# A change to a kernel

A Trainium2 kernel in Tile for eight cores. Each change is traced through the code before it is run; then its result is given, and at the end why.

## The reference

~~~python
import numpy as np
import jax
import jax.numpy as jnp
def _softmax(x, axis=-1):
    return jax.nn.softmax(x, axis=axis)
def _gelu(x):
    return jax.nn.gelu(x, approximate=True)
def _silu(x):
    return jax.nn.silu(x)
def _sigmoid(x):
    return jax.nn.sigmoid(x)
def _layernorm(x, axis=-1, eps=1e-5):
    m = jnp.mean(x, axis=axis, keepdims=True)
    v = jnp.var(x, axis=axis, keepdims=True)
    return (x - m) / jnp.sqrt(v + eps)
def _scatter_add(tgt, idx, src, axis=0):
    return tgt.at[idx].add(src)
def _segment_sum(src, seg, n):
    return jax.ops.segment_sum(src, seg, n)
kernel_name = 'mk_conv_preact_d1_conv_nchw256_61aab5'
def setup_float32(seed: int = 0):
    np.random.seed(seed)
    _w = jnp.asarray
    def _rec_inputs():
        import jax
        import jax.numpy as jnp
        _gk = jax.random.key(0)
        x = -0.0002928 + 1 * jax.random.normal(jax.random.fold_in(_gk, 1), (4, 256, 64, 64), jnp.float32)
        return x
    x = _rec_inputs()
    def _L0_conv_setup():
        import jax, jax.numpy as jnp
        import numpy as np
        B, C, H, W = (4, 256, 64, 64)
        CQ = C // 4
        key = jax.random.key(0)
        k1, k2, k3, k4, k5 = jax.random.split(key, 5)
        x = jax.random.normal(k1, (B, C, H, W), dtype=jnp.float32)
        Wq = jax.random.normal(k2, (CQ, C), dtype=jnp.float32) * (1.0 / np.sqrt(C))
        Wk = jax.random.normal(k3, (CQ, C), dtype=jnp.float32) * (1.0 / np.sqrt(C))
        Wv = jax.random.normal(k4, (C, C), dtype=jnp.float32) * (1.0 / np.sqrt(C))
        gamma = jax.random.normal(k5, (1,), dtype=jnp.float32)
        return {'x': x, 'Wq': Wq, 'Wk': Wk, 'Wv': Wv, 'gamma': gamma}
    _L0_conv_all = _L0_conv_setup()
    _L0_conv_in = {k: v for k, v in _L0_conv_all.items() if k in ('Wq', 'Wk', 'Wv', 'gamma', )}
    del _L0_conv_all
    return {
        "x": x,
        "L0_conv_Wq": _L0_conv_in["Wq"],
        "L0_conv_Wk": _L0_conv_in["Wk"],
        "L0_conv_Wv": _L0_conv_in["Wv"],
        "L0_conv_gamma": _L0_conv_in["gamma"],
    }
def reference_float32(x, L0_conv_Wq, L0_conv_Wk, L0_conv_Wv, L0_conv_gamma):
    import jax
    import jax.numpy as jnp
    def _L0_conv_ref(x, Wq, Wk, Wv, gamma):
        import jax, jax.numpy as jnp
        import numpy as np
        B, C, H, W = (4, 256, 64, 64)
        CQ = C // 4
        size = x.shape
        xf = x.reshape(size[0], size[1], -1)
        f = jnp.einsum('qc,bcn->bqn', Wq, xf)
        g = jnp.einsum('qc,bcn->bqn', Wk, xf)
        h = jnp.einsum('vc,bcn->bvn', Wv, xf)
        scores = jnp.einsum('bqn,bqm->bnm', f, g)
        beta = jax.nn.softmax(scores, axis=1)
        o = jnp.einsum('bvn,bnm->bvm', h, beta)
        out = gamma[0] * o + xf
        return out.reshape(size)
    def _gn(v, G=32, eps=1e-5):
        B_, C_, H_, W_ = v.shape
        g = v.reshape(B_, G, C_ // G, H_, W_)
        m = jnp.mean(g, axis=(2, 3, 4), keepdims=True)
        s = jnp.var(g, axis=(2, 3, 4), keepdims=True)
        return ((g - m) / jnp.sqrt(s + eps)).reshape(v.shape)
    def _ln_c(v, eps=1e-6):
        m = jnp.mean(v, axis=1, keepdims=True)
        s = jnp.var(v, axis=1, keepdims=True)
        return (v - m) / jnp.sqrt(s + eps)
    def _ln_t(v, eps=1e-5):
        m = jnp.mean(v, axis=-1, keepdims=True)
        s = jnp.var(v, axis=-1, keepdims=True)
        return (v - m) / jnp.sqrt(s + eps)
    def _to_tokens(v):
        B_, C_, H_, W_ = v.shape
        return v.reshape(B_, C_, H_ * W_).transpose(0, 2, 1)
    def _from_tokens(t, like):
        B_, C_, H_, W_ = like.shape
        return t.transpose(0, 2, 1).reshape(B_, C_, H_, W_)
    x = x + _L0_conv_ref(_gn(x), L0_conv_Wq, L0_conv_Wk, L0_conv_Wv, L0_conv_gamma)
    return x
_drawn_inputs = setup_float32
def setup_float32(seed=0):
    import zlib
    import numpy as np
    out = dict(_drawn_inputs(seed))
    spreads = {}
    factors = {}
    for name, (base, spread) in spreads.items():
        noise = np.random.default_rng([zlib.crc32(name.encode()), seed]).standard_normal(out[name].shape)
        drawn = base * np.exp(spread * noise) if base else spread * noise
        out[name] = jnp.asarray(drawn.astype(out[name].dtype))
    for name, factor in factors.items():
        out[name] = (out[name] * factor).astype(out[name].dtype)
    return out
def setup_inputs():
    return {k: jnp.asarray(v).astype(jnp.bfloat16) for k, v in setup_float32(0).items()}
def reference(**inputs):
    out = reference_float32(**{k: v.astype(jnp.float32) for k, v in inputs.items()})
    return jax.tree.map(lambda v: v.astype(jnp.bfloat16), out)
~~~

## The kernel

This version passes the check below.

~~~python
import concourse.bass as bass
from concourse import mybir
from concourse.libnrt import PhysicalAddress, get_dma_mask_from_physical, logical_to_physical_core_id
from concourse.kernels.custom_comms.mesh import tile_mesh_allgather_device
from concourse.masks import make_identity
BF16 = mybir.dt.bfloat16
F32 = mybir.dt.float32
ACTF = mybir.ActivationFunctionType
ALU = mybir.AluOpType
ET = mybir.EngineType
C, N, CQ, HALF, W = 256, 4096, 64, 2048, 256
NCH = N // 128
NBLK = HALF // W
NQ = NCH // 4
SHIFT = -30.0
NBN = 5
GROUP = [list(range(8))]
DSCALE, DLIMIT = 2.0 ** -40, 2.0 ** 60
def input_shard_spec():
    return {"x": (("core_a", "core_b"), None, None, None)}
def kernel(tc, ins, outs):
    nc = tc.nc
    x = ins["x"]
    out = outs[0]
    xf = x.rearrange("o (k p) h w -> (o p) k (h w)", p=128)
    outv = out.rearrange("b (k p) h w -> b p k (h w)", p=128)
    with (
        tc.sbuf_pool(name="big", bufs=1) as big,
        tc.sbuf_pool(name="pp", bufs=3) as ppool,
        tc.sbuf_pool(name="work", bufs=2) as work,
        tc.sbuf_pool(name="rdp", bufs=3) as rdp,
        tc.psum_pool(name="ps", bufs=1) as ps,
    ):
        recv = [big.tile([128, 7, 2, W], BF16, name=f"recv{b}") for b in range(NBLK - 1)]
        outt = [big.tile([128, 2, W], BF16, name=f"outt{b}") for b in range(NBLK - 1)]
        recl = [big.tile([128, 7, W], BF16, name=f"recl{t}") for t in range(2)]
        outl = [big.tile([128, W], BF16, name=f"outl{t}") for t in range(2)]
        xs = big.tile([128, 2, N], BF16, name="xs")
        xm = big.tile([128, 2, HALF], BF16, name="xm")
        tres = big.tile([128, 2, HALF], F32, name="tres")
        xT = big.tile([128, NCH, 2, 130], BF16, name="xT")
        f2 = big.tile([128, NCH // 2, 128], BF16, name="f2")
        wv32 = big.tile([128, 2, C], F32, name="wv32")
        g2 = big.tile([128, 512], BF16, name="g2")
        gt = big.tile([128, 3, W], BF16, name="gt")
        gx = big.tile([128, 3, W], BF16, name="gx")
        wqk = big.tile([128, C], BF16, name="wqk")
        wv = big.tile([128, 2, C], BF16, name="wv")
        w32 = big.tile([128, 2, 4, CQ], BF16, name="w32")
        wb = big.tile([128, 2, 4, CQ], BF16, name="wb")
        wvb = big.tile([128, 2, C], BF16, name="wvb")
        ident = big.tile([128, 128], BF16, name="ident")
        ones = big.tile([128, 512], BF16, name="ones")
        bd = big.tile([128, 16, 8], F32, name="bd")
        gam = big.tile([128, 1], BF16, name="gam")
        junk = [big.tile([128, 128], F32, name=f"junk{k}") for k in range(2)]
        st = big.tile([128, 2, NBN, 6], F32, name="st")
        mv = big.tile([128, 2, 2], F32, name="mv")
        e2b = big.tile([128, 2, 2], F32, name="e2b")
        nb = big.tile([128, 2], F32, name="nb")
        chk = big.tile([128, NBLK], F32, name="chk")
        okj = big.tile([128, NBLK], F32, name="okj")
        okc = big.tile([128, 1], F32, name="okc")
        every = big.tile([128, 8, 1], F32, name="every")
        ones32 = big.tile([128, 1], F32, name="ones32")
        fsum = big.tile([1, 1], F32, name="fsum")
        bad = big.tile([1, 1], mybir.dt.int32, name="bad")
        e2 = big.tile([128, 2, 2], F32, name="e2")
        gsb = big.tile([128, 2, 2], F32, name="gsb")
        m2 = big.tile([128, 2], F32, name="m2")
        vg = big.tile([128, 2], F32, name="vg")
        a = big.tile([128, 2], F32, name="a")
        ga = big.tile([128, 2], F32, name="ga")
        a1 = big.tile([128, 2], F32, name="a1")
        bb = big.tile([128, 2], F32, name="bb")
        nm = big.tile([128, 2, 3], BF16, name="nm")
        nhalf = big.tile([128, 2], F32, name="nhalf")
        bias = big.tile([128, 2], F32, name="bias")
        cst = big.tile([128, 2], F32, name="cst")
        for q in range(8):
            nc.sync.dma_start(out=xs[:, :, q * 512:(q + 1) * 512], in_=xf[:, :, q * 512:(q + 1) * 512])
            if q == 1:
                nc.scalar.dma_start(out=wqk[0:CQ, :], in_=ins["L0_conv_Wq"][:, :])
                nc.scalar.dma_start(out=wqk[CQ:128, :], in_=ins["L0_conv_Wk"][:, :])
        pid = nc.sync.partition_id()
        moff = nc.sync.snap((pid % 2) * HALF)
        nc.sync.dma_start(out=xm[:, :, 0:512], in_=xf[:, :, bass.ds(moff, 512)])
        nc.sync.dma_start(out=wv[:], in_=ins["L0_conv_Wv"].rearrange("(t p) c -> p t c", p=128))
        nc.sync.dma_start(out=gam[:], in_=ins["L0_conv_gamma"].rearrange("(o g) -> o g", o=1).to_broadcast([128, 1]))
        nc.sync.dma_start(out=xm[:, :, 512:HALF], in_=xf[:, :, bass.ds(moff + 512, HALF - 512)])
        nc.vector.memset(ones[:], 1.0)
        make_identity(nc, ident[:])
        nc.vector.memset(xT[:, :, :, 128:129], 1.0)
        nc.gpsimd.memset(bd[:], 1.0 / (8 * N))
        nc.gpsimd.affine_select(out=bd[:], in_=bd[:], compare_op=ALU.is_ge, fill=0.0, base=0,
                                pattern=[[-8, 16], [0, 8]], channel_multiplier=1)
        nc.gpsimd.affine_select(out=bd[:], in_=bd[:], compare_op=ALU.is_ge, fill=0.0, base=7,
                                pattern=[[8, 16], [0, 8]], channel_multiplier=-1)
        nc.gpsimd.memset(nhalf[:], -0.5)
        nc.gpsimd.memset(ones32[:], 1.0)
        with tc.manual_schedule(engines={ET.PE, ET.Activation, ET.DVE}):
            wu_n = [0]
            def warm(n, bank=7):
                wu_n[0] += 1
                wu = ps.tile([128, 512], F32, name=f"wu{wu_n[0]}", offset=bank * 2048)
                for i in range(n):
                    nc.tensor.matmul(wu[:], ones[:, 0:128], ones[:], start=True, stop=True)
            warm(5)
            G = [ps.tile([128, 129], F32, name=f"G{k}", offset=(4 + k) * 2048) for k in range(2)]
            def gram(q):
                for i in range(4):
                    for k in range(2):
                        ch = 4 * q + i
                        nc.tensor.matmul(G[k][:], xT[:, ch, k, 0:128], xT[:, ch, k, 0:129],
                                         start=(ch == 4 * NBN), stop=(ch == NCH - 1))
            def transposes(q, bank):
                tx = ps.tile([128, 4, 2, 128], BF16, name=f"tx{q}", offset=bank * 2048)
                for i in range(4):
                    for k in range(2):
                        ch = 4 * q + i
                        nc.tensor.transpose(tx[:, i, k, :], xs[:, k, ch * 128:(ch + 1) * 128], ident[:])
                return tx
            def xt_evac(q, tx, i0, i1, eng):
                (nc.scalar.copy if eng == "a" else nc.vector.tensor_copy)(xT[:, 4 * q + i0:4 * q + i1, :, 0:128], tx[:, i0:i1, :, :])
            def stats(q):
                for k in range(2):
                    nc.vector.bn_stats(st[:, k, q, :], xs[:, k, q * 512:(q + 1) * 512])
            def halves(q, b0, b1):
                tx = [ps.tile([128, 2, 2, 128], BF16, name=f"tx{q}_{h}", offset=bk * 2048) for h, bk in enumerate((b0, b1))]
                for i in range(4):
                    for k in range(2):
                        ch = 4 * q + i
                        nc.tensor.transpose(tx[i // 2][:, i % 2, k, :], xs[:, k, ch * 128:(ch + 1) * 128], ident[:])
                nc.scalar.copy(xT[:, 4 * q:4 * q + 2, :, 0:128], tx[0][:])
                nc.vector.tensor_copy(xT[:, 4 * q + 2:4 * q + 4, :, 0:128], tx[1][:])
            for q in range(NBN):
                stats(q)
            tx0 = transposes(0, 0)
            xt_evac(0, tx0, 0, 4, "a")
            tx1 = transposes(1, 1)
            xt_evac(1, tx1, 0, 4, "a")
            tx2 = transposes(2, 2)
            tw = ps.tile([128, 2, 128], BF16, name="tw", offset=6 * 2048)
            for k in range(2):
                nc.tensor.transpose(tw[:, k, :], wqk[:, k * 128:(k + 1) * 128], ident[:])
            for k in range(2):
                nc.scalar.copy(w32[:, k, :, :].rearrange("p (h d) c -> p h d c", d=2),
                               tw[:, k, :].rearrange("p (h o c) -> p h o c", h=2, o=1).to_broadcast([128, 2, 2, CQ]))
            xt_evac(2, tx2, 0, 4, "a")
            tx3 = transposes(3, 3)
            tx4 = transposes(4, 7)
            tx5 = transposes(5, 0)
            xt_evac(5, tx5, 0, 4, "a")
            tx6 = transposes(6, 1)
            xt_evac(6, tx6, 0, 4, "a")
            gram(5)
            cnt = 512.0 * NBN
            for k in range(2):
                nc.vector.bn_aggr(mv[:, k, :], st[:, k, :, :])
            nc.vector.tensor_mul(e2b[:, :, 1], mv[:, :, 0], mv[:, :, 0])
            nc.vector.tensor_scalar(e2b[:, :, 0], mv[:, :, 0], cnt, None, ALU.mult)
            nc.vector.tensor_add(e2b[:, :, 1], e2b[:, :, 1], mv[:, :, 1])
            nc.vector.tensor_scalar(nb[:], mv[:, :, 0], -cnt / N, None, ALU.mult)
            nc.vector.tensor_scalar(e2b[:, :, 1], e2b[:, :, 1], cnt, None, ALU.mult)
            halves(7, 0, 2)
            gram(6)
            gram(7)
            gs = ps.tile([128, 2, 2], F32, name="gs", offset=6 * 2048)
            nc.tensor.matmul(gs[:], bd[:].rearrange("p g e -> p (g e)"), e2b[:], start=True, stop=False)
            tv = ps.tile([128, 2, 2, 128], BF16, name="tv", offset=0)
            for k in range(2):
                nc.scalar.copy(e2[:, 1 - k, 0:1], G[1 - k][:, 128:129])
                nc.vector.scalar_tensor_tensor(junk[k][:], G[k][:, 0:128], 1.0, ident[:], ALU.mult, ALU.mult, accum_out=e2[:, k, 1:2])
            xt_evac(3, tx3, 0, 4, "a")
            xt_evac(4, tx4, 0, 4, "a")
            nc.tensor.matmul(gs[:], bd[:].rearrange("p g e -> p (g e)"), e2[:], start=False, stop=True)
            for k in range(2):
                for t in range(2):
                    nc.tensor.transpose(tv[:, k, t, :], wv[:, t, k * 128:(k + 1) * 128], ident[:])
            nc.scalar.copy(wv32[:], tv[:].rearrange("p k t c -> p k (t c)"))
            warm(6, 1)
            nc.vector.tensor_copy(gsb[:], gs[:])
            nc.vector.tensor_mul(m2[:], gsb[:, :, 0], gsb[:, :, 0])
            nc.vector.scalar_tensor_tensor(vg[:], gsb[:, :, 1], 1e-5, m2[:], ALU.add, ALU.subtract)
            nc.gpsimd.tensor_tensor(a[:], vg[:], nhalf[:], ALU.pow)
            mg = gsb[:, :, 0]
            nc.vector.tensor_scalar(nm[:, :, 0], mg, -1.0, None, ALU.mult)
            nc.vector.scalar_tensor_tensor(nm[:, :, 2], e2[:, :, 0], -1.0 / N, nb[:], ALU.mult, ALU.add)
            nc.vector.scalar_tensor_tensor(nm[:, :, 1], mg, -1.0, nm[:, :, 0], ALU.mult, ALU.subtract)
            for h in range(2):
                for k in range(2):
                    nc.vector.tensor_scalar(wb[:, k, 2 * h:2 * h + 2, :], w32[:, k, 2 * h:2 * h + 2, :], a[:, k:k + 1], None, ALU.mult)
            pj_n = [0]
            def pjtile():
                bank = (4, 5, 6, 7, 5, 4, 6, 6, 7)[pj_n[0]]
                pj_n[0] += 1
                return ps.tile([128, 512], F32, name=f"pj{pj_n[0]}", offset=bank * 2048)
            def mm_f(grp, pj=None, r0=0, r1=4):
                pj = pjtile() if pj is None else pj
                xg = [xs[:, k, grp * 1024:(grp + 1) * 1024].rearrange("p (r j c) -> p r j c", j=2, c=128) for k in range(2)]
                for k in range(2):
                    for j in range(2):
                        nc.tensor.matmul(pj[64 * j:64 * j + 64, r0 * 128:r1 * 128], wb[:, k, j, :], xg[k][:, r0:r1, j, :],
                                         start=(k == 0), stop=(k == 1), skip_group_check=True)
                return pj
            def mm_g(c0, c1, pj):
                for k in range(2):
                    for j in range(2):
                        nc.tensor.matmul(pj[64 * j:64 * j + 64, c0:c1], wb[:, k, 2 + j, :], xm[:, k, c0:c1],
                                         start=(k == 0), stop=(k == 1), skip_group_check=True)
            def proj_g(i0, i1):
                pj = pjtile()
                for i in range(i0, i1):
                    for k in range(2):
                        for j in range(2):
                            c0 = (2 * i + 2 + j) * W
                            nc.tensor.matmul(pj[64 * j:64 * j + 64, (i - i0) * W:(i - i0 + 1) * W], wb[:, k, 2 + j, :], xm[:, k, c0:c0 + W],
                                             start=(k == 0), stop=(k == 1), skip_group_check=True)
                evac(gt[:, i0:i1, :].rearrange("p i m -> p (i m)"), pj[:, 0:(i1 - i0) * W], bias[:, 1:2], "v")
                for j in range(2):
                    nc.sync.dma_start(out=gx[64 * j:64 * j + 64, i0:i1, :], in_=gt[64 - 64 * j:128 - 64 * j, i0:i1, :])
            def g_cols(j, b, c0=0, c1=W):
                if b < 2:
                    return g2[64 * j:64 * j + 64, b * W + c0:b * W + c1]
                src = gt if b % 2 == j else gx
                return src[64 * j:64 * j + 64, b // 2 - 1, c0:c1]
            def mm_bias(w, cols):
                for j in range(2):
                    terms = [(k, c) for c in cols for k in range(2)]
                    for n, (k, c) in enumerate(terms):
                        nc.tensor.matmul(bp[64 * j:64 * j + 64, w:w + 1], wb[:, k, 2 * w + j, :], nm[:, k, c:c + 1],
                                         start=(n == 0), stop=(n == len(terms) - 1), skip_group_check=True)
            def evac(dst, src, b, eng):
                if eng == "a":
                    nc.scalar.activation(dst, src, ACTF.Identity, bias=b)
                else:
                    nc.vector.tensor_scalar(dst, src, b, None, ALU.add)
            def f_cols(grp, lo=0, hi=4):
                return f2[:, 4 * grp + lo:4 * grp + hi, :].rearrange("p r c -> p (r c)")
            def proj_f(grp, eng):
                evac(f_cols(grp), mm_f(grp)[:], bias[:, 0:1], eng)
            bp = ps.tile([128, 2], F32, name="bp", offset=3 * 2048)
            mm_bias(0, (2,))
            pf = mm_f(0, r1=2)
            nc.vector.tensor_copy(bias[:, 0:1], bp[:, 0:1])
            mm_bias(1, (0, 1))
            pg = pjtile()
            mm_g(0, W, pg)
            nc.vector.tensor_copy(bias[:, 1:2], bp[:, 1:2])
            evac(f_cols(0, 0, 2), pf[:, 0:256], bias[:, 0:1], "a")
            evac(g2[:, 0:W], pg[:, 0:W], bias[:, 1:2], "v")
            pf1 = mm_f(0, pjtile(), r0=2)
            evac(f_cols(0, 2, 4), pf1[:, 256:512], bias[:, 0:1], "a")
            pf2 = mm_f(1)
            def vconst1():
                nc.vector.tensor_scalar(ga[:], a[:], gam[:, 0:1], None, ALU.mult)
                nc.vector.tensor_scalar(a1[:], a[:], 1.0, None, ALU.add)
                nc.vector.scalar_tensor_tensor(bb[:], mg, -1.0, a[:], ALU.mult, ALU.mult)
                for k in range(2):
                    nc.vector.tensor_scalar(wvb[:, k, :], wv32[:, k, :], ga[:, k:k + 1], None, ALU.mult)
            def vconst2():
                cp = ps.tile([128, 2, 2], F32, name="cp", offset=7 * 2048)
                for t in range(2):
                    for k in range(2):
                        nc.tensor.matmul(cp[:, t, :], wvb[:, k, t * 128:(t + 1) * 128], nm[:, k, 0:2], start=(k == 0), stop=(k == 1))
                nc.vector.tensor_add(cst[:], cp[:, :, 0], bb[:])
                nc.vector.tensor_add(cst[:], cp[:, :, 1], cst[:])
                for k in range(2):
                    nc.gpsimd.tensor_scalar(tres[:, k, :], xm[:, k, :], a1[:, k:k + 1], cst[:, k:k + 1], ALU.mult, ALU.add)
            steps = [(b, q) for b in range(NBLK) for q in range(NQ)]
            ptile = {}
            accs = {}
            tree = {}
            def scores(s):
                b, q = steps[s]
                S = ps.tile([128, 2, 2, W], F32, name=f"S{s}", offset=(s % 2) * 4096)
                for i in range(2):
                    for j in range(2):
                        ch = 4 * q + 2 * i + j
                        nc.tensor.matmul(S[:, j, i, :], f2[64 * j:64 * j + 64, ch // 2, :],
                                         g_cols(j, b), start=True, stop=True)
                if s % 2 == 0:
                    ptile[s // 2] = ppool.tile([128, 2, 2, 2, W], BF16, name="P")
                nc.scalar.activation(ptile[s // 2][:, s % 2, :, :, :], S[:], ACTF.Exp, bias=SHIFT)
            def sums(s):
                b, q = steps[s]
                if q % 2 == 0 or (b == NBLK - 1 and q == NQ - 1):
                    return
                P = ptile[s // 2]
                u = work.tile([128, 2, 2, W], BF16, name="u1", bufs=3)
                nc.vector.tensor_add(u[:], P[:, 0, :, :, :], P[:, 1, :, :, :])
                if b == NBLK - 1:
                    tree[("l", q // 2)] = u
                    if q == 5:
                        l2 = work.tile([128, 2, 2, W], BF16, name="u2")
                        nc.vector.tensor_add(l2[:], tree[("l", 0)][:], tree[("l", 1)][:])
                        l3 = work.tile([128, 2, 2, W], BF16, name="u3")
                        nc.vector.tensor_add(l3[:], l2[:], u[:])
                        l4 = work.tile([128, 2, W], BF16, name="u4")
                        nc.vector.tensor_add(l4[:], l3[:, 0, :, :], l3[:, 1, :, :])
                        tree["last"] = l4
                        for fn in late:
                            fn()
                    return
                if q % 4 == 1:
                    tree[1] = u
                else:
                    u2 = work.tile([128, 2, 2, W], BF16, name="u2")
                    nc.vector.tensor_add(u2[:], tree[1][:], u[:])
                    if q == 3:
                        tree[2] = u2
                    else:
                        tree[("u4", b)] = fold(tree[2], u2)
            def fold(p, r):
                u3 = work.tile([128, 2, 2, W], BF16, name="u3")
                nc.vector.tensor_add(u3[:], p[:], r[:])
                u4 = work.tile([128, 2, W], BF16, name="u4")
                nc.vector.tensor_add(u4[:], u3[:, 0, :, :], u3[:, 1, :, :])
                u5 = work.tile([128, W], BF16, name="u5")
                nc.vector.tensor_add(u5[:], u4[:, 0, :], u4[:, 1, :])
                return u5
            def pv(s):
                b, q = steps[s]
                if q == 0:
                    accs[b] = [ps.tile([128, 2, W], F32, name=f"acc{b}_{j}", offset=(4 + 2 * (b % 2) + j) * 2048)
                               for j in range(2)]
                P = ptile[s // 2]
                for jj in range(2):
                    for i in range(2):
                        ch = 4 * q + 2 * i + jj
                        for k in range(2):
                            for j in range(2):
                                nc.tensor.matmul(accs[b][j][:, k, :], xT[64 * j:64 * j + 64, ch, k, 0:128],
                                                 P[64 * j:64 * j + 64, s % 2, jj, i, :],
                                                 start=(ch == 0 and k == 0), stop=(ch == NCH - 1), skip_group_check=True)
            def check(b, d, rd):
                j = work.tile([128, W], F32, name="cj")
                nc.vector.scalar_tensor_tensor(j[:, 0:d.shape[1]], d, DSCALE, rd, ALU.mult, ALU.add, accum_out=chk[:, b:b + 1])
            def epilogue1(b):
                ysb = work.tile([128, 2, W], F32, name="ysb")
                nc.scalar.copy(ysb[:], accs[b][1][:])
                y = rdp.tile([128, 2, W], BF16, name="y")
                nc.vector.tensor_add(y[:], accs[b][0][:], ysb[:])
                return y
            late = []
            def denominator(b):
                base = 4 + 2 * (b % 2)
                u5 = tree[("u4", b)]
                rj = [ps.tile([128, W], F32, name=f"rep{b}_{j}", offset=(base + j) * 2048) for j in range(2)]
                for j in range(2):
                    nc.tensor.matmul(rj[j][:], ones[64 * j:64 * j + 64, 0:128], u5[64 * j:64 * j + 64, :], start=True, stop=True)
                r1 = work.tile([128, W], F32, name="r1")
                nc.scalar.copy(r1[:], rj[1][:])
                d = work.tile([128, W], F32, name="d")
                nc.vector.tensor_add(d[:], rj[0][:], r1[:])
                rd = rdp.tile([128, 1, W], F32, name="rd")
                nc.vector.reciprocal(rd[:, 0, :], d[:])
                if b == NBLK - 2:
                    late.append(lambda: check(b, d[:], rd[:, 0, :]))
                else:
                    check(b, d[:], rd[:, 0, :])
                rds[b] = rd
            def output(bs):
                base = 4 + 2 * (bs[-1] % 2)
                for i, b in enumerate(bs):
                    o = ps.tile([128, 2, W], F32, name=f"o{b}", offset=(base + i) * 2048)
                    for t in range(2):
                        for k in range(2):
                            nc.tensor.matmul(o[:, t, :], wvb[:, k, t * 128:(t + 1) * 128], pend[b][:, k, :],
                                             start=(k == 0), stop=(k == 1))
                    om = work.tile([128, 2, W], F32, name="om")
                    nc.vector.tensor_tensor(om[:], o[:], rds[b][:].to_broadcast([128, 2, W]), ALU.mult)
                    def add(b=b, om=om):
                        nc.vector.tensor_add(outt[b][:], om[:], tres[:, :, b * W:(b + 1) * W])
                    late.append(add) if b == NBLK - 2 else add()
            def last_denominator(b):
                P = ptile[(len(steps) - 1) // 2]
                parts = [tree["last"][:, i, :] for i in range(2)]
                parts += [P[:, e, jj, i, :] for e in range(2) for jj in range(2) for i in range(2)]
                dT = ps.tile([128, 2], F32, name="dT", offset=4 * 2048)
                for mt in range(2):
                    for n, p in enumerate(parts):
                        nc.tensor.matmul(dT[:, mt:mt + 1], p[:, mt * 128:(mt + 1) * 128], ones[:, 0:1],
                                         start=(n == 0), stop=(n == len(parts) - 1))
                rd = work.tile([128, 2], F32, name="rdT")
                nc.vector.reciprocal(rd[:], dT[:])
                dhi = work.tile([128, 2], BF16, name="dhi")
                nc.vector.tensor_copy(dhi[:], rd[:])
                dlo = work.tile([128, 2], F32, name="dlo")
                nc.vector.tensor_sub(dlo[:], rd[:], dhi[:])
                diag = work.tile([128, 2, 2, 128], BF16, name="diag")
                for mt in range(2):
                    nc.vector.tensor_scalar(diag[:, 0, mt, :], ident[:], rd[:, mt:mt + 1], None, ALU.mult)
                for mt in range(2):
                    nc.vector.tensor_scalar(diag[:, 1, mt, :], ident[:], dlo[:, mt:mt + 1], None, ALU.mult)
                def safe():
                    check(b, dT[:], rd[:])
                    nc.vector.tensor_scalar(okj[:], chk[:], DLIMIT, None, ALU.is_lt, ALU.add, accum_out=okc[:])
                return diag, safe
            def last_epilogue(b, diag, safe):
                yj = [work.tile([128, 2, W], BF16, name=f"yl{j}") for j in range(2)]
                o = [ps.tile([128, W], F32, name=f"ol{t}", offset=t * 2048) for t in range(2)]
                rr = ps.tile([128, 2, 128], F32, name="rr", offset=5 * 2048)
                for h in range(2):
                    nc.tensor.matmul(rr[:], ones[:, 0:128], diag[:, h, :, :], start=(h == 0), stop=(h == 1))
                for k in range(2):
                    nc.vector.tensor_copy(yj[0][:, k, :], accs[b][0][:, k, :])
                    nc.scalar.copy(yj[1][:, k, :], accs[b][1][:, k, :])
                safe()
                rd = work.tile([128, W], F32, name="rdl")
                nc.scalar.copy(rd[:], rr[:].rearrange("p t m -> p (t m)"))
                for t in range(2):
                    for n, (k, j) in enumerate(((0, 0), (0, 1), (1, 1), (1, 0))):
                        nc.tensor.matmul(o[t][:], wvb[:, k, t * 128:(t + 1) * 128], yj[j][:, k, :], start=(n == 0), stop=(n == 3))
                for t in range(2):
                    om = work.tile([128, W], F32, name="oml")
                    nc.vector.tensor_tensor(om[:], o[t][:], rd[:], ALU.mult)
                    nc.vector.tensor_add(outl[t][:], om[:], tres[:, t, b * W:(b + 1) * W])
            pend = {}
            rds = {}
            ns = len(steps)
            scores(0)
            scores(1)
            evac(f_cols(1), pf2[:], bias[:, 0:1], "v")
            pg = pjtile()
            mm_g(W, 512, pg)
            evac(g2[:, W:512], pg[:, W:512], bias[:, 1:2], "v")
            proj_f(2, "v")
            proj_f(3, "v")
            issued = 2
            for s in range(ns):
                b, q = steps[s]
                while issued < min(s + 3, ns):
                    scores(issued)
                    issued += 1
                sums(s)
                if s == ns - 1:
                    rd_last = last_denominator(b)
                pv(s)
                if b == 0 and q == 3:
                    vconst1()
                if b == 0 and q == 4:
                    vconst2()
                    proj_g(0, 2)
                    proj_g(2, 3)
                if b > 0 and q == 1:
                    denominator(b - 1)
                if b == NBLK - 1 and q == 2:
                    output([b - 1])
                if b > 0 and b % 2 == 0 and q == 3:
                    output([b - 2, b - 1])
                if q == NQ - 1 and b < NBLK - 1:
                    pend[b] = epilogue1(b)
            last_epilogue(NBLK - 1, *rd_last)
        pieces = [(recv[b][:], outt[b][:], lambda r, b=b: recv[b][:, r, :, :], (0, 1), b) for b in range(NBLK - 1)]
        pieces += [(recl[t][:], outl[t][:], lambda r, t=t: recl[t][:, r, :], (t,), NBLK - 1) for t in range(2)]
        with tc.collective(replica_groups=GROUP, sems=len(pieces) + 1,
                           shared_outs=[p[0] for p in pieces] + [every[:]]) as cc:
            def gather(part, first):
                for arm in tc.SwitchCoreId([ET.Pool, ET.SP], n=256):
                    par = arm.node_id_4 & 1
                    rank = arm.logical % 8
                    base = arm.logical - rank
                    tgt = logical_to_physical_core_id(base, par, trn_type="TRN2")
                    pa = PhysicalAddress.from_phys(tgt)
                    if not rank and first:
                        cc.wait_entry_barrier(synchronizes=[p[0] for p in pieces])
                    def own_store(src, kk, b):
                        cols = slice(b * W, (b + 1) * W)
                        own = outv[0, :, :, cols] if len(kk) == 2 else outv[0, :, kk[0], cols]
                        nc.sync.dma_start(out=own, in_=src)
                    if not rank and not first:
                        for i in part:
                            own_store(pieces[i][1], pieces[i][3], pieces[i][4])
                    for i in part:
                        rall, src, slot, kk, b = pieces[i]
                        if rank:
                            mask = get_dma_mask_from_physical(int(arm) % 128, tgt)
                            cc.remote_dma(slot(rank - 1), src, remote_sem=cc.sems[i],
                                          pid=pa.pnc, routing_id=arm.pa.rid, dma_engine_mask=mask)
                            continue
                        tot = 0
                        for r in range(1, 8):
                            sp = logical_to_physical_core_id(base + r, par, trn_type="TRN2")
                            tot += bin(get_dma_mask_from_physical(sp, tgt)).count("1")
                        if first:
                            own_store(src, kk, b)
                        cc.wait_inc(cc.sems[i], tot, acquire=[rall])
                        for k in kk:
                            got = rall[:, :, k, :] if len(kk) == 2 else rall
                            for h in (1, 0):
                                m0 = h * HALF + b * W
                                nc.sync.dma_start(out=outv[1 - h:4, :, k, m0:m0 + W].rearrange("b p m -> p b m"),
                                                  in_=got[:, 1 - h::2, :])
            gather(range(0, NBLK - 1), True)
            inc = cc.remote_dma_broadcast_einops(every[:], okc[:], remote_sem=cc.sems[len(pieces)], repeat="R p f -> S p R f")
            gather(range(NBLK - 1, NBLK + 1), False)
            cc.wait_inc(cc.sems[len(pieces)], inc, acquire=[every[:]])
        fl = ps.tile([1, 8], F32, name="fl", offset=3 * 2048)
        nc.tensor.matmul(fl[:], ones32[:], every[:].rearrange("p r f -> p (r f)"), start=True, stop=True)
        nc.vector.tensor_reduce(fsum[:], fl[:], mybir.AxisListType.X, ALU.add)
        nc.vector.tensor_scalar(bad[:], fsum[:], 8.0 * 128 * NBLK - 0.5, None, ALU.is_lt)
        any_bad = nc.values_load(bad[0:1, 0:1], min_val=0, max_val=1)
        with tc.If(any_bad > 0):
            with tc.sbuf_pool(name="slow", bufs=1) as slow:
                for b in range(NBLK):
                    cols = slice(b * W, (b + 1) * W)
                    neg = slow.tile([128, 2, 2, 128], BF16, name="neg")
                    for mt in range(2):
                        mx = slow.tile([128, 8], F32, name="mx")
                        for grp in range(4):
                            for j in range(2):
                                ST = ps.tile([128, 512], F32, name=f"ST{grp}{j}{mt}{b}", offset=(grp % 2 * 2 + j) * 2048)
                                nc.tensor.matmul(ST[:], g_cols(j, b, mt * 128, (mt + 1) * 128),
                                                 f2[64 * j:64 * j + 64, 4 * grp:4 * grp + 4, :].rearrange("p r c -> p (r c)"),
                                                 start=True, stop=True)
                                nc.vector.tensor_reduce(mx[:, 2 * grp + j:2 * grp + j + 1], ST[:], mybir.AxisListType.X, ALU.max)
                        top = slow.tile([128, 1], F32, name="top")
                        nc.vector.tensor_reduce(top[:], mx[:], mybir.AxisListType.X, ALU.max)
                        thi = slow.tile([128, 1], BF16, name="thi")
                        nc.vector.tensor_scalar(thi[:], top[:], -1.0, None, ALU.mult)
                        nhi = slow.tile([128, 1], F32, name="nhi")
                        nc.vector.tensor_copy(nhi[:], thi[:])
                        nlo = slow.tile([128, 1], F32, name="nlo")
                        nc.vector.scalar_tensor_tensor(nlo[:], top[:], -1.0, nhi[:], ALU.mult, ALU.subtract)
                        nc.vector.tensor_scalar(neg[:, 0, mt, :], ident[:], nhi[:], None, ALU.mult)
                        nc.vector.tensor_scalar(neg[:, 1, mt, :], ident[:], nlo[:], None, ALU.mult)
                    ya = [ps.tile([128, W], F32, name=f"ya{k}{b}", offset=(4 + k) * 2048) for k in range(2)]
                    da = ps.tile([128, W], F32, name=f"da{b}", offset=6 * 2048)
                    for ch in range(NCH):
                        j = ch % 2
                        first, last = ch == 0, ch == NCH - 1
                        S = ps.tile([128, W], F32, name=f"Sx{ch}{b}", offset=(ch % 4) * 2048)
                        nc.tensor.matmul(S[:], f2[64 * j:64 * j + 64, ch // 2, :], g_cols(j, b), start=True, stop=False)
                        for h in range(2):
                            nc.tensor.matmul(S[:], ones[:, 0:128], neg[:, h, :, :], start=False, stop=(h == 1))
                        P = slow.tile([128, W], BF16, name=f"Px{ch % 2}")
                        nc.scalar.activation(P[:], S[:], ACTF.Exp)
                        for k in range(2):
                            nc.tensor.matmul(ya[k][:], xT[:, ch, k, 0:128], P[:], start=first, stop=last)
                        nc.tensor.matmul(da[:], ones[:, 0:128], P[:], start=first, stop=last)
                    y = slow.tile([128, 2, W], BF16, name="yx")
                    for k in range(2):
                        nc.vector.tensor_copy(y[:, k, :], ya[k][:])
                    rd = slow.tile([128, 1, W], F32, name="rdx")
                    nc.vector.reciprocal(rd[:, 0, :], da[:])
                    o = ps.tile([128, 2, W], F32, name=f"ox{b}", offset=7 * 2048)
                    for t in range(2):
                        for k in range(2):
                            nc.tensor.matmul(o[:, t, :], wvb[:, k, t * 128:(t + 1) * 128], y[:, k, :], start=(k == 0), stop=(k == 1))
                    om = slow.tile([128, 2, W], F32, name="omx")
                    nc.vector.tensor_tensor(om[:], o[:], rd[:].to_broadcast([128, 2, W]), ALU.mult)
                    ob = slow.tile([128, 2 * W], BF16, name="ob")
                    nc.vector.tensor_add(ob[:].rearrange("p (k m) -> p k m", k=2), om[:], tres[:, :, cols])
                    got = xs[:, 0, :].rearrange("p (r f) -> p r f", r=8)
                    tile_mesh_allgather_device(tc, got, ob[:], "R p f -> S p R f", replica_groups=GROUP)
                    for r in range(8):
                        m0 = (r % 2) * HALF + b * W
                        nc.sync.dma_start(out=outv[r // 2, :, :, m0:m0 + W],
                                          in_=got[:, r, :].rearrange("p (k m) -> p k m", k=2))
~~~

## The check

Each version is built for the chip and then run in the instruction-level simulator with its race detector on. The run must end, and the outputs must be finite and agree with the reference within bounds. A version can fail by a data race, a semaphore race, a deadlock, NaN or inf, wrong values, a read of memory that it has not written, or a refusal by the build. The simulator fills memory that was never written with NaN and refuses most reads of bytes that still belong to an earlier tile. Tile gives a tile its slot at its first write; tiles of one tag take their slots in the order in which the code first writes them, while other ready work may be reordered; a deadlock over slots is found when the kernel is built.

## Change 1, to the kernel above

~~~diff
--- before.py
+++ after.py
@@ -12,10 +12,10 @@
 NCH = N // 128
 NBLK = HALF // W
 NQ = NCH // 4
-SHIFT = -30.0
+SHIFT = -60.0
 NBN = 5
 GROUP = [list(range(8))]
-DSCALE, DLIMIT = 2.0 ** -40, 2.0 ** 60
+DLIMIT = 2.0 ** 100
 def input_shard_spec():
     return {"x": (("core_a", "core_b"), None, None, None)}
 def kernel(tc, ins, outs):
@@ -335,7 +335,7 @@
                                                  start=(ch == 0 and k == 0), stop=(ch == NCH - 1), skip_group_check=True)
             def check(b, d, rd):
                 j = work.tile([128, W], F32, name="cj")
-                nc.vector.scalar_tensor_tensor(j[:, 0:d.shape[1]], d, DSCALE, rd, ALU.mult, ALU.add, accum_out=chk[:, b:b + 1])
+                nc.vector.scalar_tensor_tensor(j[:, 0:d.shape[1]], d, 1.0, rd, ALU.mult, ALU.add, accum_out=chk[:, b:b + 1])
             def epilogue1(b):
                 ysb = work.tile([128, 2, W], F32, name="ysb")
                 nc.scalar.copy(ysb[:], accs[b][1][:])
@@ -370,9 +370,7 @@
                                              start=(k == 0), stop=(k == 1))
                     om = work.tile([128, 2, W], F32, name="om")
                     nc.vector.tensor_tensor(om[:], o[:], rds[b][:].to_broadcast([128, 2, W]), ALU.mult)
-                    def add(b=b, om=om):
-                        nc.vector.tensor_add(outt[b][:], om[:], tres[:, :, b * W:(b + 1) * W])
-                    late.append(add) if b == NBLK - 2 else add()
+                    nc.vector.tensor_add(outt[b][:], om[:], tres[:, :, b * W:(b + 1) * W])
             def last_denominator(b):
                 P = ptile[(len(steps) - 1) // 2]
                 parts = [tree["last"][:, i, :] for i in range(2)]
~~~

### Trace

1. The hunks in order.
   - Hunk 1: `SHIFT` goes from -30 to -60. It is the `bias=SHIFT` of the Exp in `scores`, so it sets the magnitude of every `P`, sum, `acc`, `d` and `rd`.
   - Hunk 1 also removes `DSCALE` and sets `DLIMIT` to 2^100, which is compared with `chk` in `safe`.
   - Hunk 2: the scalar in `check` becomes 1.0. Shapes and `cj` are unchanged.
   - Hunk 3: the `outt[b]` add is traced at once for every b. For b = 6 it moves from `late` (b = 7, q = 5) to `output([6])` (b = 7, q = 2). Tag `om`, `tres` and `outt[6]` are touched.

2. Names. `DSCALE` occurred in its definition and in `check` only, and both are edited. `DLIMIT` stays defined and is used in `safe`. No undefined name is left. The scalar 1.0 and the bias -60.0 are constants of the same kind in the same operand places. The Trainium skill's page "ScalarE: Activation LUTs" says an activation takes an immediate bias, added in fp32 before the lookup.

3. Does the shift underflow the softmax? Normalised x has variance near 1, and `Wq`, `Wk` rows have norm near 1, so each of the 64 components of f and g has variance near 1 and the scores have a spread near 8. A column of 4096 scores then has its maximum in the range of roughly 15 to 50. At 15, the largest term is e^-45, about 3e-20. Bf16 has the fp32 exponent range, down to about 1e-38, so `P` is normal there. Terms flush only below a score of about -27, which is e^-42 of such a maximum, and contribute nothing visible. Relative rounding in bf16 does not depend on the shift. No column sums to zero.

4. Does anything downstream overflow or lose its scale? In a weak column `d` is about 1e-19 and `rd` about 1e19, inside fp32. `y` is bf16 near 1e-19 times x; the products with `wvb` remain far above 1e-38; `om` multiplies o by `rd` and returns to ordinary size. In the last block, `rd` splits into `dhi` and `dlo`, with `dlo` about 2^-9 of `rd`; `diag` holds `ident` times those, and the zeros stay zero since `rd` is finite. `rr` adds one nonzero entry per column in each of its two accumulating passes. All finite, and the common factor e^-60 cancels between `acc` and `d`.

5. Does the flag fire, or fail to fire? `chk[:, b]` accumulates d + 1/d over 256 columns, or 2 in the last block. Even a column whose scores are all zero gives d = 4096·e^-60, about 3.6e-23, and 1/d about 2.8e22; 256 of those make 7e24, under 2^100 = 1.27e30. A score of 60 gives exp(0) = 1, so the large side is also far below the limit. `okj` is 1 for all 8 blocks, `okc` is 8, and `fsum` over 8 cores and 128 partitions is 8192, against 8191.5 in `bad`. So `any_bad` is 0. The slow path uses its own maximum and not `SHIFT`, so it does not depend on the change.

6. The moved add, first trips. At b = 2, q = 3 `output([0, 1])` already took the immediate branch `else add()`; so did [2, 3] and [4, 5]. Those are identical in order. Only b = 6 differs.

7. At s with b = 7, q = 2: `output([6])` has base 4; `o6` is in bank 4, while `accs[7]` sits in banks 6 and 7. PE writes `o6` after `pv(s)`, DVE computes `om`, then the add. Are its inputs ready? `om` is written by the line before, on the same engine; the page "VectorE: DVE Perf Modes" says the drain alone does not make such a read safe, but both operands are Tile tiles and Tile generates that wait. `tres` is written by `nc.gpsimd.tensor_scalar` in `vconst2` at b = 0, q = 4, long before, and is likewise tracked.

8. Can the earlier add make a cycle? It needs `om` and `tres`; GpSimd's `tres` needs `xm`, `a1` and `cst`, all traced at b = 0 or before. Nothing it awaits lies behind it on DVE. Tag `om` has two slots: the sixth use is `om` of b = 5, and the seventh takes the slot of b = 4, whose add is finished earlier. Reading `om` sooner only releases it sooner.

9. What remains in `late`: the closure from `denominator(6)` at b = 7, q = 1, run at q = 5. It reads `d` and `rds[6]`, neither of whose tags is taken again after b = 6. `chk[:, 6:7]` is written there, before `safe` in `last_epilogue` reads `chk`. The loop `for fn in late` has one entry and still works.

10. Readers of `outt[6]`: `own_store` and `remote_dma` come in the collective after the manual schedule, as tracked sources. One write precedes them, now earlier.

11. Weighing: no fault was found. The riskiest new access is the add into `outt[6]`, closed by the `om` write just before it and `tres` from b = 0; the riskiest value is the smaller `d`, closed by the fp32 range and `DLIMIT = 2.0 ** 100`. The forecast is a pass.

Verdict before the run: it passes the check (chance of passing: 96 in 100).

### Result

The version passed the check.

## Why change 1 passed

A near version produced NaN or inf:

~~~text
concourse.bass_interp.WorkerFailure: Worker process crashed during simulation: 1 (exit code 1), 2 (exit code 1), 3 (exit code 1), 4 (exit code 1), 5 (exit code 1), 6 (exit code 1), 7 (exit code 1), 8 (exit code 1)
Worker 1 raised bass_rust.NonfiniteError: rd_731 has 32768 nonfinite elements, 100%
(The other workers' errors are in this exception's `raised`, and on stderr.)
~~~

From that version to this one:

~~~diff
--- before.py
+++ after.py
@@ -13,8 +13,8 @@
 NBLK = HALF // W
 NQ = NCH // 4
-SHIFT = -250.0
+SHIFT = -60.0
 NBN = 5
 GROUP = [list(range(8))]
-DSCALE, DLIMIT = 2.0 ** -40, 2.0 ** -60
+DLIMIT = 2.0 ** 100
 def input_shard_spec():
     return {"x": (("core_a", "core_b"), None, None, None)}
@@ -336,5 +336,5 @@
             def check(b, d, rd):
                 j = work.tile([128, W], F32, name="cj")
-                nc.vector.scalar_tensor_tensor(j[:, 0:d.shape[1]], d, DSCALE, rd, ALU.mult, ALU.add, accum_out=chk[:, b:b + 1])
+                nc.vector.scalar_tensor_tensor(j[:, 0:d.shape[1]], d, 1.0, rd, ALU.mult, ALU.add, accum_out=chk[:, b:b + 1])
             def epilogue1(b):
                 ysb = work.tile([128, 2, W], F32, name="ysb")
@@ -371,7 +371,5 @@
                     om = work.tile([128, 2, W], F32, name="om")
                     nc.vector.tensor_tensor(om[:], o[:], rds[b][:].to_broadcast([128, 2, W]), ALU.mult)
-                    def add(b=b, om=om):
-                        nc.vector.tensor_add(outt[b][:], om[:], tres[:, :, b * W:(b + 1) * W])
-                    late.append(add) if b == NBLK - 2 else add()
+                    nc.vector.tensor_add(outt[b][:], om[:], tres[:, :, b * W:(b + 1) * W])
             def last_denominator(b):
                 P = ptile[(len(steps) - 1) // 2]
~~~

The riskiest place is the softmax denominator. `nc.scalar.activation(..., ACTF.Exp, bias=SHIFT)` in `scores` fills `P`, the sums of `P` become `d`, and `nc.vector.reciprocal(rd[:, 0, :], d[:])` fails if `d` is zero.

`SHIFT = -60.0` keeps it safe. Even a column whose scores are all zero gives d = 4096·e^-60, about 3.6e-23, with a reciprocal near 2.8e22. Both lie well inside fp32. The factor e^-60 is common to `accs` and `d`, so it cancels in the product with `rd`.

The near version has `SHIFT = -250.0`. A normal result, above about 1.2e-38 or e^-87, would then need a score above roughly 163, while the scores here spread near 8. Of the lines that differ between the two versions, only `SHIFT` reaches `d` and this `rd`. The exponentials therefore underflowed until every `d` was zero, or too small for its reciprocal to fit in fp32.

The message fits: `rd_731 has 32768 nonfinite elements, 100%` is the whole 128 × 1 × 256 tile `rd` of `denominator`, and all eight workers stopped. The near version's `DLIMIT` played no part in that stop: `rd` was already nonfinite before `safe` compares anything.

The rule, an exponent shift that stays inside the floating-point range, is arithmetic on the code; the message confirms the place of failure.

The trace in hindsight. The forecast was right. Steps 3 to 5 decided it: the shifted exponentials that matter to a column's sum stay normal, `d` and `rd` stay finite, and the flag stays clear. The recount agrees: e^-45 is about 2.9e-20, 256 reciprocals of 2.8e22 make about 7e24 against 1.27e30, and 8 × 128 × 8 is 8192 against 8191.5. The score range in step 3 is an estimate from the input distribution, not a count; the pass shows the values agree with the reference in this run. That Tile generates waits for tracked tiles, used in step 7, fits the pass in the simulator; no run on a chip is shown.

To carry over. When a fixed softmax shift changes, compute the smallest denominator and its reciprocal from the expected score range, and check both against the fp32 range and the guard's limit.
